# A change to a kernel

A Trainium2 kernel in Tile for eight cores. Each change is traced through the code before it is run; then its result is given, and at the end why.

## The inputs

From the reference program:

~~~python
kernel_name = 'mk_metaformer_d1_conv_nchw128_661d36'
_drawn_inputs = setup_float32
def setup_float32(seed: int = 0):
    np.random.seed(seed)
    _w = jnp.asarray
    def _rec_inputs():
        import jax
        import jax.numpy as jnp
        _gk = jax.random.key(0)
        x = 7.22e-05 + 1 * jax.random.normal(jax.random.fold_in(_gk, 1), (16, 128, 64, 64), jnp.float32)
        return x
    x = _rec_inputs()
    def _L0_conv_setup():
        import jax, jax.numpy as jnp
        import numpy as np
        from jax import lax
        DN = ('NCHW', 'OIHW', 'NCHW')
        key = jax.random.key(0)
        k1, k2, k3 = jax.random.split(key, 3)
        B, C, H, W = (16, 128, 64, 64)
        hid, ker = (128, 3)
        x = jax.random.normal(k1, (B, C, H, W), dtype=jnp.float32)
        W_is = jax.random.normal(k2, (4 * hid, C, 1, ker), dtype=jnp.float32) * 0.02
        b_is = jnp.zeros((4 * hid,), dtype=jnp.float32)
        W_ss = jax.random.normal(k3, (4 * hid, hid, 1, ker), dtype=jnp.float32) * 0.02
        b_ss = jnp.zeros((4 * hid,), dtype=jnp.float32)
        return {'x': x, 'W_is': W_is, 'b_is': b_is, 'W_ss': W_ss, 'b_ss': b_ss}
    _L0_conv_all = _L0_conv_setup()
    _L0_conv_in = {k: v for k, v in _L0_conv_all.items() if k in ('W_is', 'b_is', 'W_ss', 'b_ss', )}
    del _L0_conv_all
    def _L0_ffn_setup():
        import jax, jax.numpy as jnp
        import numpy as np
        BN_EPS = 1e-05
        key = jax.random.key(0)
        k1, k2, k3 = jax.random.split(key, 3)
        B, T, I, H = (64, 2048, 128, 128)
        x = jax.random.normal(k1, (B, T, I), dtype=jnp.float32)
        W = jax.random.normal(k2, (H, I), dtype=jnp.float32) * (1.0 / np.sqrt(I))
        V = jnp.linalg.qr(jax.random.normal(k3, (H, H), dtype=jnp.float32))[0]
        gamma = jnp.ones((H,), dtype=jnp.float32)
        beta = jnp.zeros((H,), dtype=jnp.float32)
        return {'x': x, 'W': W, 'V': V, 'gamma': gamma, 'beta': beta}
    _L0_ffn_all = _L0_ffn_setup()
    _L0_ffn_in = {k: v for k, v in _L0_ffn_all.items() if k in ('W', 'V', 'gamma', 'beta', )}
    del _L0_ffn_all
    return {
        "x": x,
        "L0_conv_W_is": _L0_conv_in["W_is"],
        "L0_conv_b_is": _L0_conv_in["b_is"],
        "L0_conv_W_ss": _L0_conv_in["W_ss"],
        "L0_conv_b_ss": _L0_conv_in["b_ss"],
        "L0_ffn_W": _L0_ffn_in["W"],
        "L0_ffn_V": _L0_ffn_in["V"],
        "L0_ffn_gamma": _L0_ffn_in["gamma"],
        "L0_ffn_beta": _L0_ffn_in["beta"],
    }
def setup_float32(seed=0):
    import zlib
    import numpy as np
    out = dict(_drawn_inputs(seed))
    spreads = {'L0_conv_b_is': (0.0, 0.1),
     'L0_conv_b_ss': (0.0, 0.1),
     'L0_ffn_gamma': (1.0, 0.551),
     'L0_ffn_beta': (0.0, 0.41)}
    factors = {'L0_conv_W_ss': 4.143}
    for name, (base, spread) in spreads.items():
        noise = np.random.default_rng([zlib.crc32(name.encode()), seed]).standard_normal(out[name].shape)
        drawn = base * np.exp(spread * noise) if base else spread * noise
        out[name] = jnp.asarray(drawn.astype(out[name].dtype))
    for name, factor in factors.items():
        out[name] = (out[name] * factor).astype(out[name].dtype)
    return out
def setup_inputs():
    return {k: jnp.asarray(v).astype(jnp.bfloat16) for k, v in setup_float32(0).items()}
~~~

## The kernel

This version passes the check below.

~~~python
import concourse.bass as bass
from concourse import mybir
from concourse.libnrt import PhysicalAddress, get_dma_mask_from_physical, logical_to_physical_core_id
from concourse.masks import make_identity
BF = mybir.dt.bfloat16
F32 = mybir.dt.float32
ALU = mybir.AluOpType
ACTF = mybir.ActivationFunctionType
ET = mybir.EngineType
NB = 2
HR, WC = 64, 64
NT = HR * WC
HP = 68
XP = 66
WARM = 6
RHO2 = 1.1
L = 8
SC = 128
STREAMS = [(0, 0, 2), (0, 256, 2), (0, 512, 4), (0, 1024, 4), (0, 1536, 4)]
STREAMS += [(b, t0, L) for b in range(NB) for t0 in range(0, NT, 1024) if b or t0 >= 2048]
PIECES = [(b, t0, SC * step) for b, t0, step in STREAMS]
def input_shard_spec():
    return {"x": (("core_a", "core_b", "hbm"), None, None, None)}
def kernel(tc, ins, outs):
    nc = tc.nc
    x_d = ins["x"].rearrange("b c h w -> c b (h w)")
    out_d = outs[0].rearrange("b c h w -> b c (h w)")
    out_c = outs[0].rearrange("b c h w -> c b (h w)")
    with (
        tc.sbuf_pool(name="const", bufs=1) as cp,
        tc.sbuf_pool(name="big", bufs=1) as bp,
        tc.sbuf_pool(name="work", bufs=2) as wp,
        tc.psum_pool(name="ps", bufs=1) as pp,
        tc.tile_pool(name="dram", bufs=2, space=bass.MemoryType.DRAM) as dp,
    ):
        X = bp.tile([128, NB, NT], BF, name="X")
        XY = bp.tile([128, NB, HR, XP], BF, name="XY")
        H = bp.tile([128, NB, HR, HP], BF, name="H")
        TH = bp.tile([128, NB, NT + WARM], BF, name="TH")
        GA = bp.tile([128, 7, NB * NT], BF, name="GA")
        Yv = XY[:].rearrange("p b h w -> p (b h w)")
        wis = GA[:, 0, 0:1536].rearrange("p (g c k) -> p g c k", g=4, k=3)
        wss = GA[:, 0, 1536:3072].rearrange("p (g c k) -> p g c k", g=4, k=3)
        wis_d = ins["L0_conv_W_is"].rearrange("(g o) c u k -> o g (c u) k", g=4)
        wss_d = ins["L0_conv_W_ss"].rearrange("(g o) c u k -> o g (c u) k", g=4)
        wT = cp.tile([128, 4, 5, 128], BF, name="wT")
        wv = cp.tile([128, 2, 128], BF, name="wv")
        gb = cp.tile([128, 2], BF, name="gb")
        nc.scalar.dma_start(out=wis, in_=wis_d)
        nc.sync.dma_start(out=X[:, :, 0:256], in_=x_d[:, :, 0:256])
        for k, name in ((1, "L0_conv_b_is"), (0, "L0_conv_b_ss")):
            nc.sync.dma_start(out=wT[127:128, :, k, :], in_=ins[name].rearrange("(u g o) -> u g o", u=1, g=4))
        nc.sync.dma_start(out=X[:, :, 256:512], in_=x_d[:, :, 256:512])
        nc.sync.dma_start(out=wss, in_=wss_d)
        ones = cp.tile([1, 512], BF, name="ones")
        nc.vector.memset(ones[:, 0:65], 1.0)
        nc.vector.memset(XY[:, :, :, 0:2], 0.0)
        nc.sync.dma_start(out=XY[127:128].rearrange("p b h w -> p (b h) w")[:, :, 1:66],
                          in_=ones[:, 0:65].rearrange("p (a w) -> p a w", a=1).to_broadcast([1, NB * HR, 65]))
        nc.sync.dma_start(out=X[:, :, 512:1536], in_=x_d[:, :, 512:1536])
        nc.sync.dma_start(out=X[:, :, 1536:4096], in_=x_d[:, :, 1536:4096])
        nc.sync.dma_start(out=wv[:, 0, :], in_=ins["L0_ffn_W"][:, :])
        nc.sync.dma_start(out=wv[:, 1, :], in_=ins["L0_ffn_V"][:, :])
        nc.sync.dma_start(out=gb[:, 0:1], in_=ins["L0_ffn_gamma"].rearrange("(o u) -> o u", u=1))
        nc.sync.dma_start(out=gb[:, 1:2], in_=ins["L0_ffn_beta"].rearrange("(o u) -> o u", u=1))
        warm = cp.tile([128, 1], F32, name="warm")
        nc.vector.memset(warm[:], 0.0)
        nc.scalar.activation(warm[:], warm[:], ACTF.Sigmoid)
        ident = cp.tile([128, 128], BF, name="ident")
        make_identity(nc, ident[:])
        onec = cp.tile([128, 1], BF, name="onec")
        nc.vector.memset(onec[:], 1.0 / 128)
        mhalf = cp.tile([128, 8], F32, name="mhalf")
        nc.vector.memset(mhalf[:], -0.5)
        zeros = cp.tile([128, 512], BF, name="zeros")
        nc.vector.memset(zeros[:], 0.0)
        nc.vector.memset(ones[:, 65:], 1.0)
        cen = cp.tile([128, 128], BF, name="cen")
        nc.vector.tensor_scalar(out=cen[:], in0=ident[:], scalar1=1.0 / 128, scalar2=None, op0=ALU.subtract)
        nident = cp.tile([128, 128], BF, name="nident")
        nc.vector.tensor_scalar(out=nident[:], in0=ident[:], scalar1=-1.0, scalar2=None, op0=ALU.mult)
        nc.gpsimd.memset(H[:, :, :, 0:2], 0.0)
        nc.gpsimd.memset(H[:, :, :, 66:68], 0.0)
        for b in range(NB):
            nc.sync.dma_start(out=TH[127:128, b, WARM:].rearrange("p (a w) -> p a w", w=512),
                              in_=ones[:].rearrange("p (a w) -> p a w", a=1).to_broadcast([1, 8, 512]))
        def bank(tag, shape, dt=F32):
            return pp.tile(shape, dt, name=tag)
        def spin(n, tag):
            t = bank(tag, [128, 512])
            for _ in range(n):
                nc.tensor.matmul(t[:], zeros[:, 0:128], zeros[:], start=True, stop=True)
        def prep_is(q):
            pt = bank(f"g{q}", [128, 2, 2, 128])
            for j in range(2):
                g = 2 * q + j
                for k in range(2):
                    nc.tensor.matmul(pt[:, j, k], wis[:, g, :, k], ident[:], start=(j == 0 and k == 0), stop=False)
                    nc.tensor.matmul(pt[:, j, k], wis[:, g, 127:128, k].to_broadcast([128, 128]), nident[:],
                                     start=False, stop=(j == 1 and k == 1))
            (nc.scalar.copy if q else nc.vector.tensor_copy)(wT[0:127, 2 * q:2 * q + 2, 0:2], pt[0:127])
        def prep_ss(q):
            pt = bank("ED"[q], [128, 2, 3, 128], BF)
            for j in range(2):
                for k in range(3):
                    nc.tensor.transpose(pt[:, j, k, :], wss[:, 2 * q + j, :, k], ident[:])
            return pt
        def copy_ss(eng, pt, g, n):
            (nc.scalar.copy if eng == "act" else nc.vector.tensor_copy)(wT[:, g:g + n, 2:5], pt[:, g % 2:g % 2 + n])
        class Fast:
            def __init__(self, src, dst, eps, dtag, vtag, rtag):
                self.src, self.dst, self.eps, self.tags = src, dst, eps, (dtag, vtag, rtag)
            def rows(self, t):
                return t[0:127].rearrange("p (a w) -> p a w", w=self.dst.shape[-1]) if len(self.dst.shape) == 3 else t[0:127]
            def centre(self):
                self.d = bank(self.tags[0], [128, 256])
                nc.tensor.matmul(self.d[:], cen[:], self.src, start=True, stop=True)
            def square(self):
                self.sq = wp.tile([128, 256], BF, name="sq")
                nc.scalar.activation(self.sq[:], self.d[:], ACTF.Square)
            def copy(self, eng=None):
                (eng or nc.scalar.copy)(self.dst, self.rows(self.d[:]))
            def var(self):
                self.v = bank(self.tags[1], [128, 2])
                for j in range(2):
                    nc.tensor.matmul(self.v[:, j:j + 1], self.sq[:, j * 128:(j + 1) * 128], onec[:], start=True, stop=True)
            def rstd(self):
                ve = wp.tile([128, 2], F32, name="vef")
                self.r = wp.tile([128, 2], BF, name="rf")
                nc.vector.tensor_scalar(out=ve[:], in0=self.v[:], scalar1=self.eps, scalar2=None, op0=ALU.add)
                nc.gpsimd.tensor_tensor(out=self.r[:], in0=ve[:], in1=mhalf[:, 0:2], op=ALU.pow)
            def spread(self):
                self.rb = bank(self.tags[2], [128, 256])
                for j in range(2):
                    nc.tensor.matmul(self.rb[:, j * 128:(j + 1) * 128], self.r[:, j:j + 1].to_broadcast([128, 128]),
                                     ident[:], start=True, stop=True)
            def scale(self):
                nc.vector.tensor_tensor(out=self.dst, in0=self.dst, in1=self.rows(self.rb[:]), op=ALU.mult)
        def xcols(b, r0, nr):
            return X[:, b, r0 * 64:(r0 + nr) * 64]
        def thcols(b, r0, nr):
            return TH[:, b, WARM + r0 * 64:WARM + (r0 + nr) * 64]
        bns = cp.tile([128, 32, 6], F32, name="bns")
        nbn = [0]
        def tok_add(b, r0, nr):
            blk = xcols(b, r0, nr).rearrange("p (a w) -> p a w", w=64)
            nc.gpsimd.tensor_tensor(out=blk, in0=blk, in1=H[:, b, r0:r0 + nr, 2:66], op=ALU.add)
        from collections import defaultdict
        jobs = defaultdict(list)
        def at(step, slot, fn):
            jobs[(step, slot)].append(fn)
        def run(step, slot):
            for fn in jobs.pop((step, slot), []):
                fn()
        def plan_unit(st, kind, s, q, b, r0):
            box = {}
            def f_cen():
                box["d"] = bank("D", [128, 256])
                nc.tensor.matmul(box["d"][:], cen[:], xcols(b, r0, 4), start=True, stop=True)
            def f_sq():
                box["sq"] = wp.tile([128, 256], BF, name="sq")
                nc.scalar.activation(box["sq"][:], box["d"][:], ACTF.Square)
            def f_cp(lo, hi):
                if kind == "x":
                    dst = XY[0:127, b, r0 + lo:r0 + hi, 2:66]
                    src = box["d"][0:127].rearrange("p (a w) -> p a w", w=64)[:, lo:hi]
                else:
                    dst = thcols(b, r0 + lo, hi - lo)[0:127]
                    src = box["d"][0:127, lo * 64:hi * 64]
                nc.scalar.copy(dst, src)
            def f_v():
                box["v"] = bank("E", [128, 2])
                for j in range(2):
                    nc.tensor.matmul(box["v"][:, j:j + 1], box["sq"][:, j * 128:(j + 1) * 128], onec[:],
                                     start=True, stop=True)
            def f_eps():
                if q == 0:
                    st["ve"] = wp.tile([128, 8], F32, name="ve")
                nc.vector.tensor_scalar(out=st["ve"][:, 2 * q:2 * q + 2], in0=box["v"][:],
                                        scalar1=1e-6 if kind == "x" else 1e-5, scalar2=None, op0=ALU.add)
            at(s, "pe1", f_cen)
            at(s, "act2", f_sq)
            at(s, "act3", lambda: f_cp(0, 1))
            at(s + 1, "act1", lambda: f_cp(1, 4))
            at(s + 1, "pe0", f_v)
            at(s + 1, "dve1", f_eps)
        def plan_single(kind, s, b, r0, rb_step, wx_step=None):
            st = {}
            plan_unit(st, kind, s, 0, b, r0)
            def f_pow():
                st["r"] = wp.tile([128, 2], BF, name="r2")
                nc.gpsimd.tensor_tensor(out=st["r"][:], in0=st["ve"][:, 0:2], in1=mhalf[:, 0:2], op=ALU.pow)
            def f_rb(tag="E"):
                st["rp"] = bank(tag, [128, 256])
                for j in range(2):
                    nc.tensor.matmul(st["rp"][:, j * 128:(j + 1) * 128], st["r"][:, j:j + 1].to_broadcast([128, 128]),
                                     ident[:], start=True, stop=True)
            def f_mul():
                if kind == "x":
                    blk = XY[0:127, b, r0:r0 + 4, 2:66]
                    rr = st["rp"][0:127, :].rearrange("p (a w) -> p a w", w=64)
                else:
                    blk = thcols(b, r0, 4)[0:127]
                    rr = st["rp"][0:127, :]
                nc.vector.tensor_tensor(out=blk, in0=blk, in1=rr, op=ALU.mult)
            at(s + 1, "pool", f_pow)
            if rb_step is not None:
                at(rb_step, "pe2", f_rb)
                at(rb_step, "dve2", f_mul)
            if wx_step is not None:
                plan_wx(wx_step, b, r0)
            return f_rb, f_mul
        rpad = {kind: cp.tile([128, 128], BF, name=f"rpad{kind}") for kind in "xt"}
        for t in rpad.values():
            nc.gpsimd.memset(t[:], 0.0)
        def plan_batch(kind, s, units):
            st = {}
            for q, (b, r0) in enumerate(units):
                plan_unit(st, kind, s + q, q, b, r0)
            n = 2 * len(units)
            def f_pow():
                nc.gpsimd.tensor_tensor(out=rpad[kind][:, 0:n], in0=st["ve"][:, 0:n], in1=mhalf[:, 0:n], op=ALU.pow)
            def f_rt():
                st["rt"] = bank("E", [128, 128])
                nc.tensor.matmul(st["rt"][:], rpad[kind][:], ident[:], start=True, stop=True)
            def f_rc():
                st["rs"] = wp.tile([8, 128], BF, name="rs")
                nc.vector.tensor_copy(out=st["rs"][0:n, :], in_=st["rt"][0:n, :])
                st["rd"] = dp.tile([8, 128], BF, name="rd")
                nc.sync.dma_start(out=st["rd"][0:n, :], in_=st["rs"][0:n, :])
                st["rb"] = wp.tile([128, 1024], BF, name="rb")
                nc.sync.dma_start(out=st["rb"][:, 0:n * 128],
                                  in_=st["rd"][0:n, :].rearrange("q t -> (q t)").partition_broadcast(128))
            def f_mul(q, b, r0):
                if kind == "x":
                    blk = XY[0:127, b, r0:r0 + 4, 2:66]
                    rr = st["rb"][0:127, q * 256:(q + 1) * 256].rearrange("p (a w) -> p a w", w=64)
                else:
                    blk = thcols(b, r0, 4)[0:127]
                    rr = st["rb"][0:127, q * 256:(q + 1) * 256]
                nc.gpsimd.tensor_tensor(out=blk, in0=blk, in1=rr, op=ALU.mult)
            e = s + len(units)
            at(e, "pool", f_pow)
            late = 1 if kind == "t" else 0
            at(e + 2 + late, "pe2", f_rt)
            at(e + 2 + late, "dve2", f_rc)
            for q, (b, r0) in enumerate(units):
                at(e + 4 + late + (2 if kind == "t" and units[0][1] == 40 else 1) * (q // 2), "pool", lambda q=q, b=b, r0=r0: f_mul(q, b, r0))
            return e + 7
        def make_wx(b, r0):
            box = {}
            def f_wx(tag="E"):
                box["w"] = bank(tag, [128, 256])
                nc.tensor.matmul(box["w"][:], wvT[:, 0, :], thcols(b, r0, 4), start=True, stop=True)
            def f_bn():
                nc.vector.bn_stats(out=bns[:, nbn[0], :], in_=box["w"][:])
                nbn[0] += 1
            return f_wx, f_bn
        def plan_wx(s, b, r0):
            f_wx, f_bn = make_wx(b, r0)
            at(s, "pe2", f_wx)
            at(s, "dve2", f_bn)
        cst = [None] * NB
        live = [dict() for _ in range(NB)]
        gates = [dict() for _ in range(NB)]
        shared = {}
        def lstm_is(b, s, which):
            for n in which:
                if n in (1, 2):
                    if b == 0:
                        shared[n] = bank(("a0", "a1")[n - 1], [128, NB, 64])
                    gates[b][n] = shared[n][:, b]
                else:
                    gates[b][n] = bank(f"{'o' if n == 0 else 'g'}{b}", [128, 64])[:]
                ap = gates[b][n]
                mm = nc.tensor.matmul(ap, wT[:, n, 1, :], XY[:, b, s, 2:66], start=True, stop=False)
                nc.tensor.matmul(ap, wT[:, n, 0, :], XY[:, b, s, 1:65], start=False, stop=(s == 0))
                if n in (1, 2) and b:
                    tc.add_manual_dep(mm.ins, live[0][n].ins.name,
                                      mybir.DependencyInfo(mybir.DependencyClass.Sync, mybir.DependencyReason.DATA),
                                      reason="one engine at a time in a PSUM bank")
        def lstm_ss(b, s, which):
            if s == 0:
                return
            for n in which:
                for k in range(3):
                    nc.tensor.matmul(gates[b][n], wT[:, n, 2 + k, :], H[:, b, s - 1, 1 + k:65 + k],
                                     start=False, stop=(k == 2))
        def act_ifg(b, s):
            m = live[b]
            for key, n, fn in (("f", 1, ACTF.Sigmoid), ("i", 0, ACTF.Sigmoid), ("g", 3, ACTF.Tanh)):
                if n == 1 and s == 0:
                    continue
                m[key] = wp.tile([128, 64], BF, name=f"{key}g{b}")
                m[n] = nc.scalar.activation(m[key][:], gates[b][n], fn)
        def act_o(b):
            m = live[b]
            m["oo"] = wp.tile([128, 64], BF, name=f"oo{b}")
            m[2] = nc.scalar.activation(m["oo"][:], gates[b][2], ACTF.Sigmoid)
        def dve_fc(b, s):
            m = live[b]
            if s:
                m["fc"] = wp.tile([128, 64], F32, name=f"fc{b}")
                nc.vector.tensor_tensor(out=m["fc"][:], in0=m["f"][:], in1=cst[b][:], op=ALU.mult)
        def dve_ig(b):
            m = live[b]
            m["ig"] = wp.tile([128, 64], BF, name=f"ig{b}")
            nc.vector.tensor_tensor(out=m["ig"][:], in0=m["i"][:], in1=m["g"][:], op=ALU.mult)
        def dve_add(b, s):
            m = live[b]
            c = wp.tile([128, 64], F32, name=f"c{b}")
            if s:
                nc.vector.tensor_tensor(out=c[:], in0=m["fc"][:], in1=m["ig"][:], op=ALU.add)
            else:
                nc.vector.tensor_copy(out=c[:], in_=m["ig"][:])
            cst[b] = c
        def act_c(b):
            live[b]["th"] = wp.tile([128, 64], BF, name=f"th{b}")
            nc.scalar.activation(live[b]["th"][:], cst[b][:], ACTF.Tanh)
        def dve_h(b, s):
            nc.vector.tensor_tensor(out=H[:, b, s, 2:66], in0=live[b]["oo"][:], in1=live[b]["th"][:], op=ALU.mult)
        wvT = cp.tile([128, 2, 128], BF, name="wvT")
        wbox = {}
        wn = cp.tile([128, 1], BF, name="wn")
        bmw = cp.tile([128, 128], BF, name="bmw")
        y0 = cp.tile([128, len(STREAMS) * SC], BF, name="y0")
        TAGS = ["a0", "g0", "o0", "a1", "g1", "o1", "D", "E"]
        def prep_w():
            wbox["p"] = bank("E", [128, 2, 128])
            nc.tensor.matmul(wbox["p"][:, 0], wv[:, 0, :], ident[:], start=True, stop=False)
            nc.tensor.matmul(wbox["p"][:, 0], wv[:, 0, 127:128].to_broadcast([128, 128]), nident[:],
                             start=False, stop=False)
            nc.tensor.matmul(wbox["p"][:, 1], wv[:, 1, :], ident[:], start=False, stop=True)
        def prep_wc():
            nc.vector.tensor_scalar(out=wn[:], in0=wv[:, 0, 127:128], scalar1=-1.0, scalar2=None, op0=ALU.mult)
            nc.gpsimd.memset(bmw[:], 0.0)
            nc.gpsimd.memset(y0[:], 0.5)
            for b in range(NB):
                nc.gpsimd.memset(TH[:, b, 0:WARM], 0.0)
            nc.vector.tensor_copy(out=wvT[:], in_=wbox["p"][:])
        def start():
            two = lambda t, r0: t[:, :, r0 * 64:(r0 + 2) * 64]
            F = [Fast(two(X, 2 * i), None, 1e-6, ("o0", "o1")[i], "DE"[i], ("o0", "E")[i]) for i in range(2)]
            for i, f in enumerate(F):
                f.dst = XY[0:127, :, 2 * i:2 * i + 2, 2:66]
                f.rows = lambda t: t[0:127].rearrange("p (b a w) -> p b a w", b=2, w=64)
            F += [Fast(xcols(b, 4, 4), XY[0:127, b, 4:8, 2:66], 1e-6, ("D", "a0")[b], "E", "E") for b in range(NB)]
            spin(5, "a0")
            F[0].centre()
            F[0].square()
            F[1].centre()
            F[1].square()
            F[0].copy()
            F[1].copy()
            spin(1, "a0")
            for f in F[:2]:
                f.var()
                f.rstd()
            spin(1, "a0")
            prep_is(0)
            prep_is(1)
            F[0].spread()
            F[0].scale()
            F[2].centre()
            F[3].centre()
            F[2].square()
            F[1].spread()
            F[1].scale()
            F[2].copy(nc.vector.tensor_copy)
            lstm_is(0, 0, (0, 3))
            lstm_is(1, 0, (0, 3))
            ss0 = prep_ss(0)
            lstm_is(0, 0, (2,))
            ss1 = prep_ss(1)
            act_ifg(0, 0)
            dve_ig(0)
            dve_add(0, 0)
            copy_ss("dve", ss0, 0, 2)
            F[3].square()
            act_ifg(1, 0)
            F[3].copy()
            dve_ig(1)
            act_c(0)
            act_o(0)
            lstm_is(1, 0, (2,))
            dve_h(0, 0)
            copy_ss("act", ss1, 3, 1)
            copy_ss("dve", ss1, 2, 1)
            dve_add(1, 0)
            act_o(1)
            lstm_is(0, 1, (1, 0, 3))
            lstm_is(1, 1, (0, 3))
            act_c(1)
            dve_h(1, 0)
            box = {}
            def f_v():
                box["v"] = bank("E", [128, 4])
                for j in range(4):
                    nc.tensor.matmul(box["v"][:, j:j + 1], F[2 + j // 2].sq[:, j % 2 * 128:(j % 2 + 1) * 128], onec[:],
                                     start=True, stop=True)
            def f_eps():
                box["ve"] = wp.tile([128, 8], F32, name="ve")
                nc.vector.tensor_scalar(out=box["ve"][:, 0:4], in0=box["v"][:], scalar1=1e-6, scalar2=None, op0=ALU.add)
            def f_pow():
                r = wp.tile([128, 8], BF, name="r")
                nc.gpsimd.tensor_tensor(out=r[:, 0:4], in0=box["ve"][:, 0:4], in1=mhalf[:, 0:4], op=ALU.pow)
                for b in range(NB):
                    F[2 + b].r = r[:, 2 * b:2 * b + 2]
            at(1, "pe0", f_v)
            at(1, "dve1", f_eps)
            at(1, "pool", f_pow)
            for b, f in enumerate(F[2:]):
                at(2 + b, "pe2", f.spread)
                at(2 + b, "dve2", f.scale)
        gbox = {}
        flag = cp.tile([1, 1], mybir.dt.int32, name="flag")
        def g_mm():
            gbox["g"] = bank("E", [128, 128])
            nc.tensor.matmul(gbox["g"][:], wv[:, 1, :], wv[:, 1, :], start=True, stop=True)
        def g_rows():
            rs = wp.tile([128, 1], F32, name="rowsum")
            nc.vector.tensor_reduce(out=rs[:], in_=gbox["g"][:], axis=mybir.AxisListType.X, op=ALU.add,
                                    apply_absolute_value=True)
            gbox["big"] = wp.tile([128, 1], BF, name="big")
            nc.vector.tensor_scalar(out=gbox["big"][:], in0=rs[:], scalar1=RHO2, scalar2=None, op0=ALU.is_gt)
        def g_count():
            gbox["n"] = bank("E", [1, 1])
            nc.tensor.matmul(gbox["n"][:], gbox["big"][:], onec[:], start=True, stop=True)
        def g_flag():
            nc.vector.tensor_scalar(out=flag[:], in0=gbox["n"][:], scalar1=0.0, scalar2=None, op0=ALU.is_gt)
        at(9, "pe2", g_mm)
        at(9, "dve2", g_rows)
        at(10, "pe2", g_count)
        at(10, "dve2", g_flag)
        def batch_units(k):
            return [(0, 8 * k), (1, 8 * k), (0, 8 * k + 4), (1, 8 * k + 4)]
        for j, (b, r0) in enumerate([(0, 8), (1, 8), (0, 12), (1, 12)]):
            plan_single("x", j + 1, b, r0, j + 4)
        for k in range(2, 8):
            plan_batch("x", 8 * (k - 1) - 3, batch_units(k))
        at(8, "pe2", prep_w)
        at(8, "dve2", prep_wc)
        for k in range(6):
            for j, (b, r0) in enumerate(batch_units(k)):
                at(8 * k + 4 + 4 * (j // 2), "pool", lambda b=b, r0=r0: tok_add(b, r0, 4))
            e = plan_batch("t", 8 * (k + 1) + 1, batch_units(k))
            for j, (b, r0) in enumerate(batch_units(k)):
                if k < 5 or j < 2:
                    plan_wx(e + j + (1 if k == 5 else 0), b, r0)
        f_wx, f_bn = make_wx(0, 48)
        at(63, "pe2", f_wx)
        at(63, "dve2", f_bn)
        for r0, st, steps in ((48, 53, (57, 58, None, None)), (52, 57, (59, 60, None, None))):
            for b in range(NB):
                at(r0 + 3, "pool", lambda b=b, r0=r0: tok_add(b, r0, 4))
                plan_single("t", st + b, b, r0, steps[b], steps[2 + b])
        last = []
        for b in range(NB):
            at(59, "pool", lambda b=b: tok_add(b, 56, 4))
            last.append(plan_single("t", 61 + b, b, 56, None))
        def tok_add_last(b):
            blk = xcols(b, 60, 4).rearrange("p (a w) -> p a w", w=64)
            nc.vector.tensor_tensor(out=blk, in0=blk, in1=H[:, b, 60:64, 2:66], op=ALU.add)
        at(63, "dve3", lambda: tok_add_last(0))
        ORDER = {ET.PE, ET.Activation, ET.DVE}
        with tc.manual_schedule(engines=ORDER):
            start()
            for s in range(1, HR):
                lstm_ss(0, s, (1, 0, 3))
                act_ifg(0, s)
                dve_fc(0, s)
                dve_ig(0)
                lstm_is(0, s, (2,))
                lstm_ss(0, s, (2,))
                run(s, "pe0")
                run(s, "act1")
                act_o(0)
                run(s, "dve1")
                dve_add(0, s)
                lstm_is(1, s, (1, 0, 3) if s == 4 else (1,))
                lstm_ss(1, s, (1, 0, 3))
                run(s, "pe1")
                act_ifg(1, s)
                lstm_is(1, s, (2,))
                lstm_ss(1, s, (2,))
                act_c(0)
                dve_fc(1, s)
                dve_ig(1)
                dve_h(0, s)
                dve_add(1, s)
                run(s, "pe2")
                run(s, "act2")
                act_o(1)
                run(s, "act3")
                run(s, "dve2")
                if s + 1 < HR:
                    lstm_is(0, s + 1, (1, 0, 3))
                    if s + 1 != 4:
                        lstm_is(1, s + 1, (0, 3))
                act_c(1)
                dve_h(1, s)
                run(s, "dve3")
                run(s, "pool")
            tok_add_last(1)
            F = [Fast(xcols(b, 60, 4), thcols(b, 60, 4)[0:127], 1e-5, f"a{b}", f"g{b}", f"g{b}") for b in range(NB)]
            W = {u: make_wx(*u) for u in [(0, 44), (1, 44), (1, 48), (0, 52), (1, 52), (0, 56), (1, 56), (0, 60), (1, 60)]}
            def wx(b, r0, tag):
                W[b, r0][0](tag)
            def bn(b, r0):
                W[b, r0][1]()
            F[0].centre()
            F[0].square()
            last[0][0]("D")
            last[1][0]("E")
            F[1].centre()
            F[1].square()
            F[0].copy()
            F[1].copy()
            last[0][1]()
            last[1][1]()
            F[0].var()
            F[0].rstd()
            wx(0, 44, "o0")
            wx(1, 44, "o1")
            bn(0, 44)
            F[1].var()
            F[1].rstd()
            bn(1, 44)
            wx(1, 48, "D")
            bn(1, 48)
            spin(3, "a0")
            F[0].spread()
            F[0].scale()
            wx(0, 52, "E")
            wx(1, 52, "o0")
            bn(0, 52)
            bn(1, 52)
            spin(3, "a0")
            F[1].spread()
            F[1].scale()
            wx(0, 60, "o1")
            wx(0, 56, "D")
            wx(1, 56, "E")
            bn(0, 60)
            bn(0, 56)
            bn(1, 56)
            wx(1, 60, "a0")
            bn(1, 60)
            spin(14, "a1")
        assert not jobs, sorted(jobs)
        bad = nc.values_load(flag[0:1, 0:1], min_val=0, max_val=1)
        mv = cp.tile([128, 3], F32, name="mv")
        nc.vector.memset(mv[:, 0:1], 1.0)
        nc.vector.bn_aggr(out=mv[:, 1:3], in_=bns[:].rearrange("p a b -> p (a b)"))
        allmv = cp.tile([128, 8, 3], F32, name="allmv")
        with tc.collective(replica_groups=[list(range(8))], shared_outs=[allmv[:], GA[:]], sems=1 + len(PIECES)) as cc:
            inc = cc.remote_dma_broadcast_einops(allmv[:], mv[:], remote_sem=cc.sems[0], repeat="R p c -> S p R c")
            cc.wait_inc(cc.sems[0], inc, acquire=[allmv[:]])
            tot = cp.tile([128, 2], F32, name="tot")
            nc.vector.bn_aggr(out=tot[:], in_=allmv[:].rearrange("p r c -> p (r c)"))
            rstd = cp.tile([128, 1], F32, name="rstd")
            ve = cp.tile([128, 1], F32, name="vetot")
            nc.vector.tensor_scalar(out=ve[:], in0=tot[:, 1:2], scalar1=1e-5, scalar2=None, op0=ALU.add)
            nc.gpsimd.tensor_tensor(out=rstd[:], in0=ve[:], in1=mhalf[:, 0:1], op=ALU.pow)
            sc = cp.tile([128, 1], F32, name="sc")
            nc.vector.tensor_tensor(out=sc[:], in0=rstd[:], in1=gb[:, 0:1], op=ALU.mult)
            dg = cp.tile([128, 2, 128], BF, name="dg")
            nc.vector.tensor_scalar(out=dg[:, 0], in0=ident[:], scalar1=sc[:], scalar2=None, op0=ALU.mult)
            nc.vector.scalar_tensor_tensor(out=bmw[:, 127:128], in0=tot[:, 0:1], scalar=sc[:], in1=gb[:, 1:2],
                                           op0=ALU.mult, op1=ALU.subtract)
            nc.vector.scalar_tensor_tensor(out=dg[:, 1], in0=ident[:], scalar=sc[:], in1=dg[:, 0],
                                           op0=ALU.mult, op1=ALU.subtract)
            wps = bank("E", [128, 128])
            for j in range(2):
                nc.tensor.matmul(wps[:], wv[:, 0, :], dg[:, j], start=(j == 0), stop=False)
                nc.tensor.matmul(wps[:], wn[:].to_broadcast([128, 128]), dg[:, j], start=False, stop=False)
            nc.tensor.matmul(wps[:], bmw[:], nident[:], start=False, stop=True)
            wsT = cp.tile([128, 128], BF, name="wsT")
            nc.vector.tensor_copy(out=wsT[:], in_=wps[:])
            YP = NT + L
            HF = H[:, 0].rearrange("p h w -> p (h w)")
            def ycol(b, first, step):
                base = b * YP + L - 1 + first
                return Yv[:, base:base + (SC - 1) * step + 1:step]
            def ywarm(i, w):
                return HF[:, (2 * (i % 8) + w % 2) * SC:(2 * (i % 8) + w % 2 + 1) * SC]
            for i, (b, t0, step) in enumerate(STREAMS):
                if t0 == 0:
                    for w in range(2):
                        nc.gpsimd.memset(ywarm(i, w)[:, 0:8 // step], 0.0)
            def rnn_step(i, w, slot):
                b, t0, step = STREAMS[i]
                p = bank(TAGS[2 * slot + w % 2], [128, SC])
                tb = t0 + w
                nc.tensor.matmul(p[:], wsT[:], TH[:, b, tb:tb + (SC - 1) * step + 1:step], start=True, stop=False)
                if w == 0:
                    rhs = y0[:, i * SC:(i + 1) * SC]
                elif w <= WARM:
                    rhs = ywarm(i, w - 1)
                else:
                    rhs = ycol(b, t0 + w - WARM, step)
                nc.tensor.matmul(p[:], wvT[:, 1, :], rhs, start=False, stop=True)
                if w < WARM:
                    s0 = (WARM - 1 - w) // step + 1 if t0 == 0 else 0
                    nc.scalar.activation(ywarm(i, w)[:, s0:], p[:, s0:], ACTF.Sigmoid)
                else:
                    nc.scalar.activation(ycol(b, t0 + w - WARM + 1, step), p[:], ACTF.Sigmoid)
            Yb = Yv[:, 0:NB * YP].rearrange("p (b c) -> p b c", b=NB)
            with tc.If(bad > 0):
                nc.vector.memset(Yb[:, :, L - 1:L], 0.0)
                with tc.For_i(0, NT, L) as t:
                    for u in range(L):
                        p = bank("E", [128, NB])
                        nc.tensor.matmul(p[:], wsT[:], TH[:, :, bass.ds(t + (WARM + u), 1)], start=True, stop=False)
                        nc.tensor.matmul(p[:], wvT[:, 1, :], Yb[:, :, bass.ds(t + (L + u - 1), 1)],
                                         start=False, stop=True)
                        nc.scalar.activation(Yb[:, :, bass.ds(t + (L + u), 1)], p[:].rearrange("p (b u) -> p b u", u=1),
                                             ACTF.Sigmoid)
                for i, (b, t0, step) in enumerate(STREAMS):
                    k0 = -(-(WARM + 1) // step) if t0 == 0 else 0
                    base = b * YP + L + t0 + k0 * step - WARM - 1
                    nc.vector.tensor_copy(out=y0[:, i * SC + k0:(i + 1) * SC],
                                          in_=Yv[:, base:base + (SC - k0 - 1) * step + 1:step])
            def finish(b, t0, n):
                nc.vector.tensor_tensor(out=X[:, b, t0:t0 + n], in0=X[:, b, t0:t0 + n],
                                        in1=Yv[:, b * YP + L + t0:b * YP + L + t0 + n], op=ALU.add)
            AFTER = [[], [], [], [0, 1, 2]] + [[q - 1] for q in range(4, len(PIECES))]
            AFTER[-1].append(len(PIECES) - 1)
            def send(q):
                b, t0, n = PIECES[q]
                col = b * NT + t0
                for arm in tc.SwitchCoreId([ET.Pool, ET.SP]):
                    rank = arm.logical % 8
                    first = logical_to_physical_core_id(arm.logical - rank, arm.node_id_4, trn_type="TRN2")
                    if rank:
                        dst = PhysicalAddress.from_phys(first, node_id=arm.node_id_4)
                        mask = get_dma_mask_from_physical(int(arm) % 128, first)
                        cc.remote_dma(GA[:, rank - 1, col:col + n], X[:, b, t0:t0 + n], remote_sem=cc.sems[1 + q],
                                      pid=dst.pnc, routing_id=dst.rid, dma_engine_mask=mask)
                    else:
                        total = sum(bin(get_dma_mask_from_physical(
                            logical_to_physical_core_id(arm.logical + r, arm.node_id_4, trn_type="TRN2"), first)).count("1")
                            for r in range(1, 8))
                        nc.sync.dma_start(out=out_d[b, :, t0:t0 + n], in_=X[:, b, t0:t0 + n])
                        for u in AFTER[q]:
                            ub, ut, un = PIECES[u]
                            uc = ub * NT + ut
                            cc.wait_inc(cc.sems[1 + u], total, acquire=[GA[:, :, uc:uc + un]])
                            nc.sync.dma_start(out=out_c[:, 2 + ub:16:2, ut:ut + un], in_=GA[:, :, uc:uc + un])
            active, nxt = [[i, 0] for i in range(4)], 4
            while any(active):
                ended = []
                with tc.manual_schedule(engines=ORDER):
                    while not ended:
                        for slot, st in enumerate(active):
                            if st:
                                rnn_step(*st, slot)
                                st[1] += 1
                                if st[1] == WARM + STREAMS[st[0]][2]:
                                    ended.append(st[0])
                                    finish(*PIECES[st[0]])
                                    active[slot] = None
                for q in ended:
                    send(q)
                for slot in range(4):
                    if active[slot] is None and nxt < len(STREAMS):
                        active[slot] = [nxt, 0]
                        nxt += 1
~~~

## The check

Each version is built for the chip and then run in the instruction-level simulator with its race detector on. The run must end, and the outputs must be finite and agree with the reference within bounds. A version can fail by a data race, a semaphore race, a deadlock, NaN or inf, wrong values, a read of memory that it has not written, or a refusal by the build. The simulator fills memory that was never written with NaN and refuses most reads of bytes that still belong to an earlier tile. Tile gives a tile its slot at its first write; tiles of one tag take their slots in the order in which the code first writes them, while other ready work may be reordered; a deadlock over slots is found when the kernel is built. The race detector takes semaphore waits and drains, with what follows from them, as order. Queue order serves between TensorE's matmuls and transposes, except in the row-tile case below; on another engine it does not order a compute instruction's write after an earlier compute instruction's read, whatever the distance. It also counts as data races, when nothing orders them, two engines on one PSUM bank and 32-partition quadrant, reads included; two matmuls from different row tiles of one tiling mode into one bank and quadrant; and two Pool instructions in which different Q7 cores both read or both write the same 16 partitions, the cores being counted from each operand's start partition. A wait on an engine's compute instruction covers its earlier compute instructions. Most reads of SBUF or PSUM bytes last written under another tensor's name are refused, padding included.

## Change 1, to the kernel above

~~~diff
--- before.py
+++ after.py
@@ -445,23 +445,29 @@
                 at(8 * k + 4 + 4 * (j // 2), "pool", lambda b=b, r0=r0: tok_add(b, r0, 4))
             e = plan_batch("t", 8 * (k + 1) + 1, batch_units(k))
             for j, (b, r0) in enumerate(batch_units(k)):
-                if k < 5 or j < 2:
+                if k < 5 or j < 1:
                     plan_wx(e + j + (1 if k == 5 else 0), b, r0)
-        f_wx, f_bn = make_wx(0, 48)
-        at(63, "pe2", f_wx)
-        at(63, "dve2", f_bn)
         for r0, st, steps in ((48, 53, (57, 58, None, None)), (52, 57, (59, 60, None, None))):
             for b in range(NB):
                 at(r0 + 3, "pool", lambda b=b, r0=r0: tok_add(b, r0, 4))
                 plan_single("t", st + b, b, r0, steps[b], steps[2 + b])
-        last = []
         for b in range(NB):
             at(59, "pool", lambda b=b: tok_add(b, 56, 4))
-            last.append(plan_single("t", 61 + b, b, 56, None))
-        def tok_add_last(b):
-            blk = xcols(b, 60, 4).rearrange("p (a w) -> p a w", w=64)
-            nc.vector.tensor_tensor(out=blk, in0=blk, in1=H[:, b, 60:64, 2:66], op=ALU.add)
-        at(63, "dve3", lambda: tok_add_last(0))
+            plan_single("t", 60 + b, b, 56, 62 + b)
+        def last_rows(r0, dtag, vtag, rtag):
+            return Fast(X[:, :, r0 * 64:(r0 + 2) * 64], TH[0:127, :, WARM + r0 * 64:WARM + (r0 + 2) * 64], 1e-5,
+                        dtag, vtag, rtag)
+        def tok_last(eng, b0, nb, r0):
+            blk = X[:, b0:b0 + nb, r0 * 64:(r0 + 2) * 64].rearrange("p b (a w) -> p b a w", w=64)
+            eng.tensor_tensor(out=blk, in0=blk, in1=H[:, b0:b0 + nb, r0:r0 + 2, 2:66], op=ALU.add)
+        U = [last_rows(60, "D", "E", "a0"), last_rows(62, "D", "E", "E")]
+        at(61, "pool", lambda: tok_last(nc.gpsimd, 0, 2, 60))
+        at(63, "pe0", U[0].centre)
+        at(63, "act1", U[0].square)
+        at(63, "act2", U[0].copy)
+        at(63, "pe1", U[0].var)
+        at(63, "dve2", U[0].rstd)
+        at(63, "dve2b", lambda: tok_last(nc.vector, 0, 1, 62))
         ORDER = {ET.PE, ET.Activation, ET.DVE}
         with tc.manual_schedule(engines=ORDER):
             start()
@@ -497,86 +503,76 @@
                     lstm_is(0, s + 1, (1, 0, 3))
                     if s + 1 != 4:
                         lstm_is(1, s + 1, (0, 3))
+                run(s, "dve2b")
                 act_c(1)
                 dve_h(1, s)
-                run(s, "dve3")
                 run(s, "pool")
-            tok_add_last(1)
-            F = [Fast(xcols(b, 60, 4), thcols(b, 60, 4)[0:127], 1e-5, f"a{b}", f"g{b}", f"g{b}") for b in range(NB)]
-            W = {u: make_wx(*u) for u in [(0, 44), (1, 44), (1, 48), (0, 52), (1, 52), (0, 56), (1, 56), (0, 60), (1, 60)]}
-            def wx(b, r0, tag):
-                W[b, r0][0](tag)
-            def bn(b, r0):
-                W[b, r0][1]()
-            F[0].centre()
-            F[0].square()
-            last[0][0]("D")
-            last[1][0]("E")
-            F[1].centre()
-            F[1].square()
-            F[0].copy()
-            F[1].copy()
-            last[0][1]()
-            last[1][1]()
-            F[0].var()
-            F[0].rstd()
-            wx(0, 44, "o0")
-            wx(1, 44, "o1")
-            bn(0, 44)
-            F[1].var()
-            F[1].rstd()
-            bn(1, 44)
-            wx(1, 48, "D")
-            bn(1, 48)
-            spin(3, "a0")
-            F[0].spread()
-            F[0].scale()
-            wx(0, 52, "E")
-            wx(1, 52, "o0")
-            bn(0, 52)
-            bn(1, 52)
-            spin(3, "a0")
-            F[1].spread()
-            F[1].scale()
-            wx(0, 60, "o1")
-            wx(0, 56, "D")
-            wx(1, 56, "E")
-            bn(0, 60)
-            bn(0, 56)
-            bn(1, 56)
-            wx(1, 60, "a0")
-            bn(1, 60)
+            tok_last(nc.vector, 1, 1, 62)
+            def cols(b, r0):
+                return TH[:, :, WARM + r0 * 64:WARM + (r0 + 2) * 64] if b is None else thcols(b, r0, 4)
+            def wx(tag, *units):
+                t = bank(tag, [128, 256 * len(units)])
+                for i, u in enumerate(units):
+                    nc.tensor.matmul(t[:, 256 * i:256 * (i + 1)], wvT[:, 0, :], cols(*u), start=True, stop=True)
+                def stats():
+                    nc.vector.bn_stats(out=bns[:, nbn[0], :], in_=t[:])
+                    nbn[0] += 1
+                return stats
+            bn1 = wx("o0", (1, 40), (0, 44))
+            bn2 = wx("g0", (1, 44), (0, 48))
+            bn1()
+            spin(1, "a1")
+            U[1].centre()
+            U[1].square()
+            U[1].copy()
+            U[0].spread()
+            U[0].scale()
+            bn3 = wx("o1", (1, 48), (0, 52))
+            bn4 = wx("g1", (1, 52), (0, 56))
+            spin(1, "a1")
+            U[1].var()
+            U[1].rstd()
+            bn2()
+            bn3()
+            bn5 = wx("o0", (1, 56), (None, 60))
+            spin(2, "a1")
+            U[1].spread()
+            U[1].scale()
+            bn6 = wx("a0", (None, 62))
+            bn4()
+            bn6()
+            bn5()
             spin(14, "a1")
         assert not jobs, sorted(jobs)
         bad = nc.values_load(flag[0:1, 0:1], min_val=0, max_val=1)
         mv = cp.tile([128, 3], F32, name="mv")
         nc.vector.memset(mv[:, 0:1], 1.0)
-        nc.vector.bn_aggr(out=mv[:, 1:3], in_=bns[:].rearrange("p a b -> p (a b)"))
+        nc.vector.bn_aggr(out=mv[:, 1:3], in_=bns[:, 0:nbn[0]].rearrange("p a b -> p (a b)"))
         allmv = cp.tile([128, 8, 3], F32, name="allmv")
         with tc.collective(replica_groups=[list(range(8))], shared_outs=[allmv[:], GA[:]], sems=1 + len(PIECES)) as cc:
             inc = cc.remote_dma_broadcast_einops(allmv[:], mv[:], remote_sem=cc.sems[0], repeat="R p c -> S p R c")
             cc.wait_inc(cc.sems[0], inc, acquire=[allmv[:]])
             tot = cp.tile([128, 2], F32, name="tot")
             nc.vector.bn_aggr(out=tot[:], in_=allmv[:].rearrange("p r c -> p (r c)"))
-            rstd = cp.tile([128, 1], F32, name="rstd")
-            ve = cp.tile([128, 1], F32, name="vetot")
-            nc.vector.tensor_scalar(out=ve[:], in0=tot[:, 1:2], scalar1=1e-5, scalar2=None, op0=ALU.add)
-            nc.gpsimd.tensor_tensor(out=rstd[:], in0=ve[:], in1=mhalf[:, 0:1], op=ALU.pow)
-            sc = cp.tile([128, 1], F32, name="sc")
-            nc.vector.tensor_tensor(out=sc[:], in0=rstd[:], in1=gb[:, 0:1], op=ALU.mult)
+            bnv = cp.tile([128, 3], F32, name="bnv")
+            ve, rstd, sc = bnv[:, 0:1], bnv[:, 1:2], bnv[:, 2:3]
             dg = cp.tile([128, 2, 128], BF, name="dg")
-            nc.vector.tensor_scalar(out=dg[:, 0], in0=ident[:], scalar1=sc[:], scalar2=None, op0=ALU.mult)
-            nc.vector.scalar_tensor_tensor(out=bmw[:, 127:128], in0=tot[:, 0:1], scalar=sc[:], in1=gb[:, 1:2],
-                                           op0=ALU.mult, op1=ALU.subtract)
-            nc.vector.scalar_tensor_tensor(out=dg[:, 1], in0=ident[:], scalar=sc[:], in1=dg[:, 0],
-                                           op0=ALU.mult, op1=ALU.subtract)
-            wps = bank("E", [128, 128])
-            for j in range(2):
-                nc.tensor.matmul(wps[:], wv[:, 0, :], dg[:, j], start=(j == 0), stop=False)
-                nc.tensor.matmul(wps[:], wn[:].to_broadcast([128, 128]), dg[:, j], start=False, stop=False)
-            nc.tensor.matmul(wps[:], bmw[:], nident[:], start=False, stop=True)
             wsT = cp.tile([128, 128], BF, name="wsT")
-            nc.vector.tensor_copy(out=wsT[:], in_=wps[:])
+            def weights():
+                nc.vector.tensor_scalar(out=ve, in0=tot[:, 1:2], scalar1=1e-5, scalar2=None, op0=ALU.add)
+                nc.gpsimd.tensor_tensor(out=rstd, in0=ve, in1=mhalf[:, 0:1], op=ALU.pow)
+                nc.vector.tensor_tensor(out=sc, in0=rstd, in1=gb[:, 0:1], op=ALU.mult)
+                nc.vector.tensor_scalar(out=dg[:, 0], in0=ident[:], scalar1=sc, scalar2=None, op0=ALU.mult)
+                nc.vector.scalar_tensor_tensor(out=bmw[:, 127:128], in0=tot[:, 0:1], scalar=sc, in1=gb[:, 1:2],
+                                               op0=ALU.mult, op1=ALU.subtract)
+                nc.vector.scalar_tensor_tensor(out=dg[:, 1], in0=ident[:], scalar=sc, in1=dg[:, 0],
+                                               op0=ALU.mult, op1=ALU.subtract)
+                wps = bank("E", [128, 128])
+                for j in range(2):
+                    nc.tensor.matmul(wps[:], wv[:, 0, :], dg[:, j], start=(j == 0), stop=False)
+                    nc.tensor.matmul(wps[:], wn[:].to_broadcast([128, 128]), dg[:, j], start=False, stop=False)
+                nc.tensor.matmul(wps[:], bmw[:], nident[:], start=False, stop=True)
+                nc.vector.tensor_copy(out=wsT[:], in_=wps[:])
             YP = NT + L
             HF = H[:, 0].rearrange("p h w -> p (h w)")
             def ycol(b, first, step):
@@ -607,6 +603,7 @@
                     nc.scalar.activation(ycol(b, t0 + w - WARM + 1, step), p[:], ACTF.Sigmoid)
             Yb = Yv[:, 0:NB * YP].rearrange("p (b c) -> p b c", b=NB)
             with tc.If(bad > 0):
+                weights()
                 nc.vector.memset(Yb[:, :, L - 1:L], 0.0)
                 with tc.For_i(0, NT, L) as t:
                     for u in range(L):
@@ -621,6 +618,7 @@
                     base = b * YP + L + t0 + k0 * step - WARM - 1
                     nc.vector.tensor_copy(out=y0[:, i * SC + k0:(i + 1) * SC],
                                           in_=Yv[:, base:base + (SC - k0 - 1) * step + 1:step])
+            weights()
             def finish(b, t0, n):
                 nc.vector.tensor_tensor(out=X[:, b, t0:t0 + n], in0=X[:, b, t0:t0 + n],
                                         in1=Yv[:, b * YP + L + t0:b * YP + L + t0 + n], op=ALU.add)
~~~

### Trace

1. The diff, in order.
 - Hunk 1a: `j < 2` becomes `j < 1` for k = 5, so unit (1, 40) leaves the in-loop statistics. The `make_wx(0, 48)` jobs of step 63 go.
 - Hunk 1b: rows 56 now use `plan_single("t", 60 + b, b, 56, 62 + b)`, one step earlier and with a scheduled spread and multiply (tag E).
 - Hunk 1c: rows 60-63 become two `Fast` objects over both images, with tags (D, E, a0) and (D, E, E). U[0] gets jobs in step 63, in slots pe0, act1, act2, pe1, dve2.
 - Hunk 2: `run(s, "dve2b")` is added and `dve3` removed. The tail is rewritten with 512-column banks and six `bn_stats`. `bn_aggr` reads `bns[:, 0:nbn[0]]`. `ve`, `rstd` and `sc` become slices of `bnv`. The folded weights move into `weights()`.
 - Hunks 3 and 4: `weights()` is called inside the `If` and again after it.

2. Statistics coverage. For k = 0..4, four units each give 20 entries. For k = 5, j = 0 gives one more, (0, 40), at step 60 + 0 + 1 = 61. The tail adds six, so `nbn[0]` is 27 of the 32 rows. Tail pairs: (1,40)+(0,44), (1,44)+(0,48), (1,48)+(0,52), (1,52)+(0,56), (1,56)+rows 60-61 of both images, then rows 62-63 of both. Every token is counted once. `bn6` holds 256 columns against 512 for the others. The cross-core `mv` triple carries a 1.0 beside mean and variance, so aggregation uses per-entry counts, and the passing entries are three-value groups of this kind. The slice 0:27 avoids unwritten rows. This count agrees.

3. Shapes of the last rows. U[0].dst is `TH[0:127, :, 3846:3974]`, shape [127, 2, 128]. `rows` sees a three-dimensional dst and views [127, 256] as [127, 2, 128]. The src [128, 2, 128] feeds a [128, 256] bank, as `two(X, ...)` does in `start()`. In `wx`, two 256-column fp32 halves fill exactly one 2 KiB bank. Both matmuls have start=True, and the second clears only written-bits, never data, as the Trainium skill's PSUM page states. Nothing accumulates, so the first half stands.

4. Are rows 56 ready one step earlier? `tok_add(b, 56, 4)` runs in slot pool of step 59, after `dve_h(1, 59)` has written H row 59. `f_cen` for b = 0 is in pe1 of step 60. For b = 1 it is in pe1 of step 61. Both follow. `tok_last` of rows 60-61 is in pool of step 61, after H row 61, and U[0].centre reads X in pe0 of step 63. These data orders are covered by Tile's dependencies.

5. Tag D, one slot. Unit (0, 56): written step 60 pe1, last read by `f_cp(1, 4)` in act1 of step 61. Unit (1, 56): written step 61 pe1, last read in act1 of step 62. U[0].centre: step 63 pe0, read in act1 and act2 of step 63. Each last reader is listed before the next writer, so D hands over cleanly.

6. Tag E near the end. Step 61: `f_v` of (0, 56) in pe0, read in dve1; then `f_wx` of (0, 40) in pe2, read in dve2. Step 62: `f_v` of (1, 56) in pe0, read in dve1; then `f_rb` of (0, 56) in pe2, read by `f_mul` in dve2. Both steps hand E over in order.

7. Step 63 puts two E tiles in flight. `at(63, "pe1", U[0].var)` writes v with `bank(self.tags[1], [128, 2])`, tags[1] being "E". Its only reader is U[0].rstd, `in0=self.v[:]` on `nc.vector`, in dve2. Between them pe2 runs `f_rb` of (1, 56), whose rb_step is 62 + 1 = 63 and whose tag defaults to "E". Its tile rp is read by `f_mul`, also in dve2 of step 63. Which of the two dve2 jobs comes first?

8. `at` appends and `run` walks the list front to back. `plan_single("t", 60 + b, b, 56, 62 + b)` is called in the loop above, and for b = 1 it appends `f_mul` to jobs[(63, "dve2")]. `at(63, "dve2", U[0].rstd)` is printed after that loop. No other job lands in this slot: the removed `f_bn` was the earlier one. So the list is [`f_mul`, U[0].rstd].

9. Order of each engine in step 63. PE: U[0].centre, the LSTM matmuls, the v matmuls into E, more LSTM matmuls, then the rp matmuls into E. DVE: ..., `dve_add(1, 63)`, `f_mul` reading rp, then the `tensor_scalar` reading v. The block is `tc.manual_schedule(engines=ORDER)` with PE, Activation and DVE, so these engines keep the written order.

10. Can rp get its slot? The pool is `tc.psum_pool(name="ps", bufs=1)`, so tag E has one slot, and v was first written before rp. rp's first matmul needs v released, and the release depends on every accessor of v, including the `tensor_scalar` of rstd. That instruction follows `f_mul` on DVE. `f_mul` takes `rr = st["rp"][0:127, :]`, which needs the rp matmuls. The cycle is rp matmul -> release of v -> rstd -> `f_mul` -> rp matmul.

11. Could another bank break the cycle? U[0]'s a0 is its spread tag, used only in the tail; v stays on E. `f_rb` is called by `run` as `fn()` with no argument, so its tag stays E. Could Pool help? `f_mul` of `plan_single` is on `nc.vector`, not Pool, so it shares the pinned queue with rstd. Nothing printed opens the cycle.

12. Rest of the tail, briefly. o0 is written for `bn1`, read at `bn1()`, and rewritten for bn5 afterwards. On E, U[1].var is read by U[1].rstd before U[1].spread reuses the tag. U[0].spread takes a0 and U[0].scale reads it before bn6's tile. D is used again by U[1].centre after U[0].copy. These hand over in order.

13. `weights()`. The call in the `If` gives the loop its wsT, and the call after it rewrites ve, rstd, sc, dg, bmw and wsT from the same `tot`. `tot`, `wn`, `gb` and `ident` are unchanged between the calls, so the values repeat. The gpsimd pow and the vector operations act on [128, 1] SBUF slices, with semaphores from Tile.

14. Weighing. Coverage, shapes, D and the tail come out consistent. The certain fault is in step 63: v and rp share the single E slot, while DVE is pinned to read rp before v. It depends on no timing and no data, and slot deadlocks are found when the kernel is built, so it should come before any value is computed. The forecast is a deadlock over tag E.

Verdict before the run: it deadlocks (chance of passing: 4 in 100).

### Result

The version deadlocked.

~~~text
concourse.bass_interp.DeadlockException: Deadlock detected!
Tile E_6285 (needed by I-6286, InstMatmult from kernel.py::196) is waiting for a slot of tag 'E' (without tag= or offset=, a tile's tag is its name) of pool 'ps' (bufs=1); all of that tag's slots are held by E_6262.
If the tiles on a line above must be live at the same time, raise bufs= for their tag or give some of them another tag.
Core 0, ins I-6287, InstMatmult from kernel.py::196 deadlocked waiting for instruction I-6286, InstMatmult from kernel.py::196 to start in instruction I-6287
Core 0, ins I-6291, InstTensorTensor from kernel.py::205 deadlocked waiting for instruction I-6286, InstMatmult from kernel.py::196 to complete in instruction I-6291
Core 0, ins I-6291, InstTensorTensor from kernel.py::205 deadlocked waiting for instruction I-6287, InstMatmult from kernel.py::196 to complete in instruction I-6291
Core 0, ins I-6294, InstTensorScalarPtr from kernel.py::130 deadlocked waiting for instruction I-6291, InstTensorTensor from kernel.py::205 to start in instruction I-6294
Core 0, ins I-6295, InstTensorTensor from kernel.py::131 deadlocked waiting for instruction I-6294, InstTensorScalarPtr from kernel.py::130 to complete in instruction I-6295
Core 0, ins I-6296, InstTensorTensor from kernel.py::462 deadlocked waiting for instruction I-6294, InstTensorScalarPtr from kernel.py::130 to start in instruction I-6296
Core 0, ins I-6299, InstTensorTensor from kernel.py::321 deadlocked waiting for instruction I-6296, InstTensorTensor from kernel.py::462 to start in instruction I-6299
Core 0, ins I-6300, InstTensorTensor from kernel.py::462 deadlocked waiting for instruction I-6299, InstTensorTensor from kernel.py::321 to complete in instruction I-6300
Core 0, ins I-6302, InstMatmult from kernel.py::516 deadlocked waiting for instruction I-6287, InstMatmult from kernel.py::196 to start in instruction I-6302
Core 0, ins I-6303, InstMatmult from kernel.py:
~~~

## Trying a fix

Step 10 found this cycle: `E_6262` is v, `E_6285` is rp, I-6286 and I-6287 are the rp matmuls, I-6291 is `f_mul`, and I-6294 is the `tensor_scalar` of `rstd`. The reader of v must precede `f_mul` on DVE. The message is cut after I-6303.

~~~diff
--- before.py
+++ after.py
@@ -467,5 +467,5 @@
         at(63, "act2", U[0].copy)
         at(63, "pe1", U[0].var)
-        at(63, "dve2", U[0].rstd)
+        at(63, "pe1", U[0].rstd)
         at(63, "dve2b", lambda: tok_last(nc.vector, 0, 1, 62))
         ORDER = {ET.PE, ET.Activation, ET.DVE}
~~~

In slot pe1 `U[0].rstd` follows `U[0].var` and comes before both `f_rb` and `f_mul`, so v is released without rp. DVE then waits for matmuls that need only `centre` and `square`, both written earlier. The tile of `r` must last until the tail, and `rf` has two slots for its two late users. The tail and the second `weights()` have not run yet, which is the remaining risk. Chance of passing: 87 in 100.

The patched version passed the check.

The pass confirms that reading v in slot pe1 opens the ring, and it shows no second fault behind it; the patched version was not run on a chip. The patch cures the fault and keeps the whole change. It changes the order on DVE: in step 63 DVE now waits for v before `dve_fc(1, s)`, `dve_ig(1)`, `dve_h(0, s)` and `dve_add(1, s)`. Queueing `U[0].rstd` first in dve2 would also mend it.

## Why change 1 failed

With bufs=1, a tile's last reader must come, on a pinned engine, before any instruction that needs the next tile of that tag. The rule comes from the message and from `tc.manual_schedule(engines=ORDER)`. Before the change step 63 also used E twice, but v of unit (1, 56) was read by `f_eps` in dve1, ahead of `f_wx` in pe2 and `f_bn` in dve2.

On a chip. The build stops while the instructions are being ordered, so no program exists and nothing reaches a chip.

The trace in hindsight. The forecast was right. Steps 8 and 10 decided it, and both hold. One sentence of step 13 is too wide: the slices of `bnv` are [128, 1], but `weights()` also writes `dg` in [128, 128] blocks, and its last vector copy reads `wps` in PSUM. Step 2's count weighting, from "three-value groups of this kind", is an inference about entries that the code makes six wide (`[128, 32, 6]`); its total recounts as 20 + 1 + 6 = 27. The patched version keeps the 27-row slice, the two-image tail and both `weights()` calls, so its pass settles those doubts for the simulator within the bounds of the check, except for the values of the `weights()` call inside the `If`: that arm runs only when `bad` is 1, and the inputs draw V as the orthonormal factor of a QR, so the absolute row sums that `g_rows` takes of V's product with its own transpose should stay near 1, below `RHO2 = 1.1`. The trace named no second fault, and the run found none.

To carry over. When jobs are moved into a list-driven slot under a pinned schedule, write out each engine's final list for that step: with bufs=1, the earlier tile's last reader must come before any instruction on the same engine that needs the next tile of that tag, and must not wait for such an instruction through another engine.
